# A change to a kernel

A Trainium2 kernel in Tile. Each change is traced through the code before it is run; then its result is given, and at the end why.

## The inputs

The reference program's inputs, by name, type and shape:

~~~text
x: float32 [3327, 1024]
adj: float32 [3327, 3327]
L0_gnn_adj_scaling_factor: float32 []
L0_gnn_weight: float32 [1024, 1024]
L0_gnn_wgt_alpha: float32 []
L0_gnn_act_alpha: float32 []
L0_gnn_act_alpha2: float32 []
L1_gnn_W: float32 [8, 1024, 64]
L1_gnn_a1: float32 [8, 64]
L1_gnn_a2: float32 [8, 64]
L1_gnn_W1: float32 [256, 512]
L1_gnn_b1: float32 [256]
L1_gnn_W2: float32 [256, 256]
L1_gnn_b2: float32 [256]
L1_gnn_W3: float32 [512, 256]
L1_gnn_b3: float32 [512]
L1_gnn_W4: float32 [1024, 512]
L1_gnn_b4: float32 [1024]
~~~

## The kernel

This version passes the check below.

~~~python
from contextlib import ExitStack
import concourse.bass as bass
import concourse.tile as tile
from concourse import mybir
from concourse._compat import with_exitstack
from concourse.masks import make_identity
F32 = mybir.dt.float32
BF16 = mybir.dt.bfloat16
AF = mybir.ActivationFunctionType
ALU = mybir.AluOpType
AX = mybir.AxisListType
PSUM = bass.MemoryType.PSUM
DRAM = bass.MemoryType.DRAM
P = 128
N = 3327
T = (N + P - 1) // P
NP = T * P
F = 1024
KF = F // P
FC = F // 512
NH = 8
HD = 64
EMB = NH * HD
HG = 4
D1, D2, D3 = 256, 256, 512
EPS = 1e-5
SLOPE = 0.2
NEG = -(2.0**53)
LOWEST = -3.0e38
ROUND = 12582912.0
QA = 15.0
QW = 7.0
def rows_of(t):
    return min(P, N - t * P)
@with_exitstack
def two_layer_kernel(
    ctx: ExitStack,
    tc: tile.TileContext,
    x: bass.AP,
    adj: bass.AP,
    adj_t: bass.AP,
    asf: bass.AP,
    w0: bass.AP,
    wgt_alpha: bass.AP,
    act_alpha: bass.AP,
    act_alpha2: bass.AP,
    w_heads: bass.AP,
    a1: bass.AP,
    a2: bass.AP,
    w1t: bass.AP,
    b1: bass.AP,
    w2t: bass.AP,
    b2: bass.AP,
    w3t: bass.AP,
    b3: bass.AP,
    w4t: bass.AP,
    b4: bass.AP,
    out: bass.AP,
):
    nc = tc.nc
    const = ctx.enter_context(tc.tile_pool(name="const", bufs=1))
    dram = ctx.enter_context(tc.tile_pool(name="dram", bufs=1, space=DRAM))
    small = ctx.enter_context(tc.tile_pool(name="small", bufs=4))
    ident = const.tile([P, P], F32, name="ident")
    make_identity(nc, ident)
    ident_b = const.tile([P, P], BF16, name="ident_b")
    nc.vector.tensor_copy(ident_b, ident)
    ones = const.tile([P, P], F32, name="ones")
    nc.gpsimd.memset(ones, 1.0)
    x1_d = dram.tile([N, F], F32, name="x1_d")
    wh_d = dram.tile([N, EMB], F32, name="wh_d")
    enc_d = dram.tile([N, EMB], F32, name="enc_d")
    src_all = const.tile([P, T, NH], F32, name="src_all")
    dst_all = const.tile([P, T, NH], F32, name="dst_all")
    def scalar(ap, name):
        t = const.tile([P, 1], F32, name=name)
        nc.sync.dma_start(t, ap.rearrange("(o d) -> o d", o=1).to_broadcast([P, 1]))
        return t
    def reciprocal(t, name):
        r = const.tile([P, 1], F32, name=name)
        nc.vector.reciprocal(r, t)
        return r
    def scaled(t, c, name):
        r = const.tile([P, 1], F32, name=name)
        nc.vector.tensor_scalar(r, t, c, None, ALU.mult)
        return r
    asf_t = scalar(asf, "asf_t")
    wa_t = scalar(wgt_alpha, "wa_t")
    aa_t = scalar(act_alpha, "aa_t")
    aa2_t = scalar(act_alpha2, "aa2_t")
    r_asf = reciprocal(asf_t, "r_asf")
    r_wa = reciprocal(wa_t, "r_wa")
    r_aa = reciprocal(aa_t, "r_aa")
    r_aa2 = reciprocal(aa2_t, "r_aa2")
    act_delta = scaled(aa_t, 1.0 / QA, "act_delta")
    wgt_delta = scaled(wa_t, 1.0 / QW, "wgt_delta")
    sup_delta = scaled(aa2_t, 1.0 / QA, "sup_delta")
    def inverse_std(var, n, eps, tag):
        v = small.tile([P, 1], F32, tag=f"{tag}v", name=f"{tag}v")
        nc.vector.tensor_scalar(v[:n], var, eps, None, ALU.add)
        s = small.tile([P, 1], F32, tag=f"{tag}s", name=f"{tag}s")
        nc.scalar.activation(s[:n], v[:n], AF.Sqrt)
        r = small.tile([P, 1], F32, tag=f"{tag}r", name=f"{tag}r")
        nc.vector.reciprocal(r[:n], s[:n])
        q = small.tile([P, 1], F32, tag=f"{tag}q", name=f"{tag}q")
        nc.vector.scalar_tensor_tensor(q[:n], v[:n], r[:n], s[:n], ALU.mult, ALU.add)
        nc.vector.tensor_scalar(q[:n], q[:n], 0.5, None, ALU.mult)
        nc.vector.reciprocal(r[:n], q[:n])
        return r
    def normalised(dst, src, n):
        stats = small.tile([P, FC, 6], F32, tag="stats", name="stats")
        for c in range(FC):
            nc.vector.bn_stats(stats[:n, c, :], src[:n, c * 512 : (c + 1) * 512])
        mv = small.tile([P, 2], F32, tag="mv", name="mv")
        nc.vector.bn_aggr(mv[:n], stats[:n].rearrange("p c s -> p (c s)"))
        r = inverse_std(mv[:n, 1:2], n, EPS, "ln")
        nc.vector.tensor_scalar(dst[:n], src[:n], mv[:n, 0:1], r[:n], ALU.subtract, ALU.mult)
    with tc.tile_pool(name="supp", bufs=1) as supp:
        s_int = supp.tile([P, T, F], F32, name="s_int")
        with tc.tile_pool(name="wq", bufs=1) as wqp, tc.tile_pool(
            name="s1", bufs=2
        ) as s1, tc.tile_pool(name="s1_tp", bufs=2, space=PSUM) as tp_ps, tc.tile_pool(
            name="s1_mm", bufs=2, space=PSUM
        ) as mm_ps:
            w = wqp.tile([P, KF, F], F32, name="w")
            for k in range(KF):
                nc.sync.dma_start(w[:, k, :], w0[k * P : (k + 1) * P, :])
            w_int = wqp.tile([P, KF, F], BF16, name="w_int")
            def total(parts, tag):
                col = small.tile([P, 1], F32, tag=f"{tag}c", name=f"{tag}c")
                nc.vector.tensor_reduce(col, parts, AX.X, ALU.add)
                ps = mm_ps.tile([P, F], F32, tag="mm", name=f"{tag}p")
                nc.tensor.matmul(ps[:, 0:1], ones, col, start=True, stop=True)
                return ps[:, 0:1]
            sums = small.tile([P, KF], F32, name="sums")
            nc.vector.tensor_reduce(sums, w, AX.X, ALU.add)
            mean = small.tile([P, 1], F32, name="mean")
            nc.vector.tensor_scalar(mean, total(sums, "wm"), 1.0 / (F * F), None, ALU.mult)
            squares = small.tile([P, KF], F32, name="squares")
            for k in range(KF):
                nc.vector.tensor_scalar(w[:, k, :], w[:, k, :], mean, None, ALU.subtract)
                sq = s1.tile([P, F], F32, tag="ws", name="sq")
                nc.scalar.activation(sq, w[:, k, :], AF.Square, accum_out=squares[:, k : k + 1])
            var = small.tile([P, 1], F32, name="var")
            nc.vector.tensor_scalar(var, total(squares, "wv"), 1.0 / (F * F - 1), None, ALU.mult)
            r_std = inverse_std(var, P, 0.0, "w")
            for k in range(KF):
                wk = w[:, k, :]
                nc.vector.tensor_scalar(wk, wk, r_std, r_wa, ALU.mult, ALU.mult)
                nc.vector.tensor_scalar(wk, wk, 1.0, -1.0, ALU.min, ALU.max)
                nc.vector.tensor_scalar(wk, wk, QW, ROUND, ALU.mult, ALU.add)
                nc.scalar.activation(w_int[:, k, :], wk, AF.Copy, bias=-ROUND)
            for t in range(T):
                n = rows_of(t)
                xt = s1.tile([P, F], F32, name="xt", bufs=3)
                nc.sync.dma_start(xt[:n], x[t * P : t * P + n, :])
                normalised(xt, xt, n)
                nc.vector.tensor_scalar(xt[:n], xt[:n], 0.0, r_aa[:n], ALU.max, ALU.mult)
                nc.vector.tensor_scalar(xt[:n], xt[:n], 1.0, QA, ALU.min, ALU.mult)
                xq = s1.tile([P, F], BF16, name="xq")
                nc.vector.tensor_scalar(xq[:n], xt[:n], ROUND, -ROUND, ALU.add, ALU.add)
                tp = tp_ps.tile([P, KF, P], BF16, name="tp")
                for k in range(KF):
                    nc.tensor.transpose(tp[:, k, :n], xq[:n, k * P : (k + 1) * P], ident_b[:n, :n])
                xqt = s1.tile([P, KF, P], BF16, name="xqt")
                nc.scalar.copy(xqt[:, :, :n], tp[:, :, :n])
                mm = mm_ps.tile([P, F], F32, tag="mm", name="mm")
                for c in range(FC):
                    for k in range(KF):
                        nc.tensor.matmul(
                            mm[:n, c * 512 : (c + 1) * 512],
                            xqt[:, k, :n],
                            w_int[:, k, c * 512 : (c + 1) * 512],
                            start=(k == 0),
                            stop=(k == KF - 1),
                        )
                st = s_int[:n, t, :]
                nc.scalar.activation(st, mm[:n], AF.Copy, scale=act_delta[:n])
                nc.vector.tensor_scalar(st, st, wgt_delta[:n], 0.0, ALU.mult, ALU.max)
                nc.vector.tensor_scalar(st, st, r_aa2[:n], 1.0, ALU.mult, ALU.min)
                nc.vector.tensor_scalar(st, st, QA, ROUND, ALU.mult, ALU.add)
                nc.scalar.activation(st, st, AF.Copy, bias=-ROUND)
        with tc.tile_pool(name="wh", bufs=1) as whp, tc.tile_pool(
            name="at", bufs=2
        ) as atp, tc.tile_pool(name="s2", bufs=2) as s2, tc.tile_pool(
            name="s2_mm", bufs=2, space=PSUM
        ) as mm_ps, tc.tile_pool(name="s2_tp", bufs=2, space=PSUM) as tp_ps, tc.tile_pool(
            name="s2_wh", bufs=2, space=PSUM
        ) as wh_ps:
            whead = whp.tile([P, KF, EMB], F32, name="whead")
            nc.sync.dma_start(whead, w_heads.rearrange("(k p) e -> p k e", p=P))
            a1_t = whp.tile([P, EMB], F32, name="a1_t")
            nc.sync.dma_start(a1_t, a1.partition_broadcast(P))
            a2_t = whp.tile([P, EMB], F32, name="a2_t")
            nc.sync.dma_start(a2_t, a2.partition_broadcast(P))
            def heads(t, h):
                n = rows_of(t)
                ht = s2.tile([P, KF, P], F32, name="ht", bufs=1)
                for g in range(KF // 4):
                    tp = tp_ps.tile([P, 4, P], F32, name="tp2")
                    for q in range(4):
                        k = 4 * g + q
                        nc.tensor.transpose(tp[:, q, :n], h[:n, k * P : (k + 1) * P], ident[:n, :n])
                    nc.scalar.activation(ht[:, 4 * g : 4 * g + 4, :n], tp[:, :, :n], AF.Relu)
                whm = wh_ps.tile([P, EMB], F32, name="whm")
                for k in range(KF):
                    nc.tensor.matmul(
                        whm[:n], ht[:, k, :n], whead[:, k, :], start=(k == 0), stop=(k == KF - 1)
                    )
                wht = s2.tile([P, EMB], F32, name="wht")
                nc.scalar.copy(wht[:n], whm[:n])
                nc.gpsimd.dma_start(wh_d[t * P : t * P + n, :], wht[:n])
                for a_t, e_all in ((a1_t, src_all), (a2_t, dst_all)):
                    prod = s2.tile([P, EMB], F32, name="prod")
                    nc.vector.tensor_tensor(prod[:n], wht[:n], a_t[:n], ALU.mult)
                    nc.vector.tensor_reduce(
                        e_all[:n, t, :], prod[:n].rearrange("p (h d) -> p h d", d=HD), AX.X, ALU.add
                    )
            before = None
            for t in range(T):
                n = rows_of(t)
                at = atp.tile([P, T, P], F32, name="at")
                nc.sync.dma_start(at, adj_t[t])
                xt = s2.tile([P, F], F32, name="xt2")
                nc.sync.dma_start(xt[:n], x[t * P : t * P + n, :])
                mm = mm_ps.tile([P, F], F32, name="mm2")
                for j in range(T):
                    m = rows_of(j)
                    for c in range(FC):
                        nc.tensor.matmul(
                            mm[:n, c * 512 : (c + 1) * 512],
                            at[:m, j, :n],
                            s_int[:m, j, c * 512 : (c + 1) * 512],
                            start=(j == 0),
                            stop=(j == T - 1),
                        )
                y = s2.tile([P, F], F32, name="y")
                nc.scalar.activation(y[:n], mm[:n], AF.Copy, scale=r_asf[:n])
                nc.vector.tensor_scalar(y[:n], y[:n], asf_t[:n], sup_delta[:n], ALU.mult, ALU.mult)
                nc.vector.tensor_tensor(xt[:n], xt[:n], y[:n], ALU.add)
                nc.gpsimd.dma_start(x1_d[t * P : t * P + n, :], xt[:n])
                normalised(y, xt, n)
                if before is not None:
                    heads(*before)
                before = (t, y)
            heads(*before)
    with tc.tile_pool(name="rows", bufs=1) as rowp, tc.tile_pool(
        name="whg", bufs=1
    ) as whgp, tc.tile_pool(name="adjp", bufs=2) as adjp, tc.tile_pool(
        name="zp", bufs=3
    ) as zp, tc.tile_pool(name="ptp", bufs=4) as ptp, tc.tile_pool(
        name="s3", bufs=2
    ) as s3, tc.tile_pool(name="s3_tp", bufs=4, space=PSUM) as tp_ps, tc.tile_pool(
        name="s3_h", bufs=2, space=PSUM
    ) as h_ps:
        chunks = [range(c, min(c + 4, T)) for c in range(0, T, 4)]
        ones_row = const.tile([P, T, HG], F32, name="ones_row")
        nc.gpsimd.memset(ones_row, 1.0)
        def head_rows(g):
            dst = rowp.tile([P, HG, NP], F32, name="dst")
            for t in range(T):
                n = rows_of(t)
                diag = s3.tile([P, HG, P], F32, name="diag")
                for h in range(HG):
                    e = dst_all[:n, t, g * HG + h : g * HG + h + 1]
                    nc.vector.tensor_scalar(diag[:n, h, :], ident[:n], e, None, ALU.mult)
                ps = tp_ps.tile([P, HG, P], F32, tag="tp", name="dst_ps")
                nc.tensor.matmul(ps, ones[:n], diag[:n], start=True, stop=True)
                nc.scalar.copy(dst[:, :, t * P : (t + 1) * P], ps)
            return dst
        def head_features(g):
            whg = whgp.tile([P, T, HG, HD + 1], F32, name="whg")
            cols = slice(g * HG * HD, (g + 1) * HG * HD)
            nc.vector.memset(whg[:, T - 1], 0.0)
            for h in range(HG):
                c = slice(g * HG * HD + h * HD, g * HG * HD + (h + 1) * HD)
                nc.sync.dma_start(
                    whg[:, : T - 1, h, :HD],
                    wh_d[: (T - 1) * P, c].rearrange("(t p) d -> p t d", p=P),
                )
            n = rows_of(T - 1)
            nc.sync.dma_start(
                whg[:n, T - 1, :, :HD],
                wh_d[(T - 1) * P :, cols].rearrange("p (h d) -> p h d", d=HD),
            )
            nc.vector.tensor_copy(whg[:, : T - 1, :, HD], ones_row[:, : T - 1])
            nc.vector.tensor_copy(whg[:n, T - 1, :, HD], ones_row[:n, T - 1])
            return whg
        def softmax(t, g, h, mask, dst):
            n = rows_of(t)
            src = src_all[:n, t, g * HG + h : g * HG + h + 1]
            z = zp.tile([P, NP], F32, name="z")
            top = small.tile([P, 1], F32, name="top")
            nc.vector.tensor_tensor_reduce(
                z[:n], mask[:n], dst[:n, h, :], 1.0, LOWEST, ALU.add, ALU.max, top[:n]
            )
            low = small.tile([P, 1], F32, name="low")
            nc.vector.tensor_scalar(low[:n], top[:n], src, -1.0, ALU.add, ALU.mult)
            nc.vector.scalar_tensor_tensor(low[:n], low[:n], SLOPE, low[:n], ALU.mult, ALU.min)
            nc.scalar.activation(z[:n], z[:n], AF.Identity, bias=src)
            nc.vector.scalar_tensor_tensor(z[:n], z[:n], SLOPE, z[:n], ALU.mult, ALU.max)
            nc.scalar.activation(z[:n], z[:n], AF.Exp, bias=low[:n])
            return z
        def finish(t, g, hp):
            n = rows_of(t)
            rs = small.tile([P, HG, 1], F32, name="rs")
            nc.vector.reciprocal(rs[:n], hp[:n, :, HD : HD + 1])
            ht = s3.tile([P, HG, HD], F32, name="ht3")
            for h in range(HG):
                nc.vector.tensor_scalar(ht[:n, h], hp[:n, h, :HD], rs[:n, h], None, ALU.mult)
            ex = s3.tile([P, HG, HD], F32, name="ex")
            nc.vector.tensor_scalar(ex[:n], ht[:n], 0.0, None, ALU.min)
            nc.scalar.activation(ex[:n], ex[:n], AF.Exp)
            nc.vector.scalar_tensor_tensor(ht[:n], ex[:n], -1.0, ht[:n], ALU.add, ALU.max)
            nc.gpsimd.dma_start(
                enc_d[t * P : t * P + n, g * HG * HD : (g + 1) * HG * HD],
                ht[:n].rearrange("p h d -> p (h d)"),
            )
        for g in range(NH // HG):
            dst = head_rows(g)
            whg = head_features(g)
            waiting = []
            def weigh(t, h, chunk, pt, hp):
                n = rows_of(t)
                for q, j in enumerate(chunk):
                    nc.tensor.matmul(
                        hp[:n, h, :],
                        pt[:, q, :n],
                        whg[:, j, h, :],
                        start=(j == 0),
                        stop=(j == T - 1),
                    )
                if h == HG - 1 and chunk[-1] == T - 1:
                    finish(t, g, hp)
            for t in range(T):
                n = rows_of(t)
                mask = adjp.tile([P, NP], F32, name="mask")
                nc.sync.dma_start(mask[:n], adj[t * P : t * P + n, :])
                nc.vector.tensor_scalar(mask[:n], mask[:n], 0.0, NEG, ALU.is_le, ALU.mult)
                hp = h_ps.tile([P, HG, HD + 1], F32, name="hp")
                for h in range(HG):
                    z = softmax(t, g, h, mask, dst)
                    for i, chunk in enumerate(chunks):
                        m = len(chunk)
                        tp = tp_ps.tile([P, 4, P], F32, tag="tp", name="tp3")
                        for q, j in enumerate(chunk):
                            nc.tensor.transpose(
                                tp[:, q, :n], z[:n, j * P : (j + 1) * P], ident[:n, :n]
                            )
                        pt = ptp.tile([P, 4, P], F32, name="pt")
                        if i % 2:
                            nc.vector.tensor_copy(pt[:, :m, :n], tp[:, :m, :n])
                        else:
                            nc.scalar.copy(pt[:, :m, :n], tp[:, :m, :n])
                        waiting.append((t, h, chunk, pt, hp))
                        if len(waiting) > 2:
                            weigh(*waiting.pop(0))
            for step in waiting:
                weigh(*step)
    with tc.tile_pool(name="mw", bufs=1) as mw, tc.tile_pool(name="s4", bufs=2) as s4, tc.tile_pool(
        name="s4_ps", bufs=4, space=PSUM
    ) as ps_p, tc.tile_pool(name="s4_o", bufs=2, space=PSUM) as o_ps:
        def weight(ap, k, m, name):
            wt = mw.tile([P, k, m], F32, name=name)
            nc.sync.dma_start(wt, ap.rearrange("(k p) m -> p k m", p=P))
            return wt
        def bias(ap, m, name):
            bt = mw.tile([P, m], F32, name=name)
            with nc.allow_non_contiguous_dma(reason="a bias of a few hundred elements"):
                nc.sync.dma_start(bt, ap.rearrange("(m p) -> p m", p=P))
            return bt
        w1, bb1 = weight(w1t, EMB // P, D1, "w1"), bias(b1, D1 // P, "bb1")
        w2, bb2 = weight(w2t, D1 // P, D2, "w2"), bias(b2, D2 // P, "bb2")
        w3, bb3 = weight(w3t, D2 // P, D3, "w3"), bias(b3, D3 // P, "bb3")
        w4 = weight(w4t, D3 // P, F, "w4")
        bb4 = mw.tile([P, F], F32, name="bb4")
        nc.sync.dma_start(bb4, b4.partition_broadcast(P))
        def dense(xt, k_n, wt, bt, m_n, cols, tag):
            yt = s4.tile([P, m_n, 512], F32, tag=tag, name=tag)
            for m in range(m_n):
                ps = ps_p.tile([P, 512], F32, tag="ps", name=f"{tag}_ps")
                for k in range(k_n):
                    nc.tensor.matmul(
                        ps[:, :cols],
                        wt[:, k, m * P : (m + 1) * P],
                        xt[:, k, :cols],
                        start=(k == 0),
                        stop=(k == k_n - 1),
                    )
                nc.scalar.activation(
                    yt[:, m, :cols], ps[:, :cols], AF.Relu, bias=bt[:, m : m + 1]
                )
            return yt
        for t0 in range(0, T, 4):
            tiles = range(t0, min(t0 + 4, T))
            cols = sum(rows_of(t) for t in tiles)
            enc = s4.tile([P, 4, EMB], F32, name="enc")
            x1 = s4.tile([P, 4, F], F32, name="x1")
            for q, t in enumerate(tiles):
                n = rows_of(t)
                nc.sync.dma_start(enc[:n, q, :], enc_d[t * P : t * P + n, :])
                nc.sync.dma_start(x1[:n, q, :], x1_d[t * P : t * P + n, :])
            enct = s4.tile([P, EMB // P, 512], F32, name="enct")
            for k in range(EMB // P):
                tp = ps_p.tile([P, 512], F32, tag="ps", name="tp4")
                for q, t in enumerate(tiles):
                    n = rows_of(t)
                    nc.tensor.transpose(
                        tp[:, q * P : q * P + n], enc[:n, q, k * P : (k + 1) * P], ident[:n, :n]
                    )
                nc.vector.tensor_copy(enct[:, k, :cols], tp[:, :cols])
            h1 = dense(enct, EMB // P, w1, bb1, D1 // P, cols, "h1")
            h2 = dense(h1, D1 // P, w2, bb2, D2 // P, cols, "h2")
            h3 = dense(h2, D2 // P, w3, bb3, D3 // P, cols, "h3")
            for q, t in enumerate(tiles):
                n = rows_of(t)
                ps = o_ps.tile([P, F], F32, name="o")
                for c in range(FC):
                    for k in range(D3 // P):
                        nc.tensor.matmul(
                            ps[:n, c * 512 : (c + 1) * 512],
                            h3[:, k, q * P : q * P + n],
                            w4[:, k, c * 512 : (c + 1) * 512],
                            start=(k == 0),
                            stop=(k == D3 // P - 1),
                        )
                yo = s4.tile([P, F], F32, name="yo")
                nc.vector.tensor_tensor(yo[:n], ps[:n], bb4[:n], ALU.add)
                nc.vector.tensor_tensor(yo[:n], yo[:n], x1[:n, q, :], ALU.add)
                nc.gpsimd.dma_start(out[t * P : t * P + n, :], yo[:n])
def kernel(**inputs):
    import numpy as np
    import concourse.bacc as bacc
    from concourse.bass_utils import run_bass_kernel_spmd
    a = {name: np.asarray(v) for name, v in inputs.items()}
    adj_t = np.pad(a["adj"].T, ((0, NP - N), (0, NP - N)))
    given = {
        "x": a["x"],
        "adj": np.pad(a["adj"], ((0, 0), (0, NP - N))),
        "adj_t": adj_t.reshape(T, P, T, P).transpose(2, 1, 0, 3),
        "asf": a["L0_gnn_adj_scaling_factor"].reshape(1),
        "w0": a["L0_gnn_weight"],
        "wgt_alpha": a["L0_gnn_wgt_alpha"].reshape(1),
        "act_alpha": a["L0_gnn_act_alpha"].reshape(1),
        "act_alpha2": a["L0_gnn_act_alpha2"].reshape(1),
        "w_heads": a["L1_gnn_W"].transpose(1, 0, 2).reshape(F, EMB),
        "a1": a["L1_gnn_a1"].reshape(EMB),
        "a2": a["L1_gnn_a2"].reshape(EMB),
        "w1t": a["L1_gnn_W1"].T,
        "b1": a["L1_gnn_b1"],
        "w2t": a["L1_gnn_W2"].T,
        "b2": a["L1_gnn_b2"],
        "w3t": a["L1_gnn_W3"].T,
        "b3": a["L1_gnn_b3"],
        "w4t": a["L1_gnn_W4"].T,
        "b4": a["L1_gnn_b4"],
    }
    nc = bacc.Bacc("TRN2", target_bir_lowering=False, num_devices=1)
    arrays, args = {}, []
    for name, v in given.items():
        v = np.ascontiguousarray(v)
        arrays[f"in_{name}"] = v
        args.append(
            nc.dram_tensor(f"in_{name}", v.shape, mybir.dt.from_np(v.dtype), kind="ExternalInput").ap()
        )
    args.append(nc.dram_tensor("out_0", (N, F), F32, kind="ExternalOutput").ap())
    with tile.TileContext(nc) as tc:
        two_layer_kernel(tc, *args)
    return run_bass_kernel_spmd(nc, [arrays], core_ids=[0]).results[0]["out_0"]
~~~

## The check

Each version is built for the chip and then run in the instruction-level simulator with its race detector on. The run must end, and the outputs must be finite and agree with the reference within bounds. A version can fail by a data race, a semaphore race, a deadlock, NaN or inf, wrong values, a read of memory that it has not written, or a refusal by the build. The simulator fills memory that was never written with NaN and refuses most reads of bytes that still belong to an earlier tile. Tile gives a tile its slot at its first write; tiles of one tag take their slots in the order in which the code first writes them, while other ready work may be reordered; a deadlock over slots is found when the kernel is built.

## Change 1, to the kernel above

~~~diff
--- before.py
+++ after.py
@@ -6,6 +6,8 @@
 from concourse.masks import make_identity
 F32 = mybir.dt.float32
 BF16 = mybir.dt.bfloat16
+F32R = mybir.dt.float32r
+U8 = mybir.dt.uint8
 AF = mybir.ActivationFunctionType
 ALU = mybir.AluOpType
 AX = mybir.AxisListType
@@ -15,21 +17,23 @@
 N = 3327
 T = (N + P - 1) // P
 NP = T * P
+TH = T // 2
 F = 1024
 KF = F // P
 FC = F // 512
 NH = 8
 HD = 64
 EMB = NH * HD
-HG = 4
+HC = HD + 1
+HW = 4 * HC
+NPAIR = NH // 2
 D1, D2, D3 = 256, 256, 512
 EPS = 1e-5
 SLOPE = 0.2
-NEG = -(2.0**53)
-LOWEST = -3.0e38
 ROUND = 12582912.0
 QA = 15.0
 QW = 7.0
+SUBS = [range(0, 7), range(7, 13), range(13, 20), range(20, 26)]
 def rows_of(t):
     return min(P, N - t * P)
 @with_exitstack
@@ -68,10 +72,13 @@
     ones = const.tile([P, P], F32, name="ones")
     nc.gpsimd.memset(ones, 1.0)
     x1_d = dram.tile([N, F], F32, name="x1_d")
-    wh_d = dram.tile([N, EMB], F32, name="wh_d")
+    mask_d = dram.tile([T, P, T, P], U8, name="mask_d")
+    feat_d = dram.tile([NH, T, P, HW], F32, name="feat_d")
+    dsum_d = dram.tile([NPAIR, T, P, HW], F32, name="dsum_d")
+    src_d = dram.tile([NH, NP], F32, name="src_d")
     enc_d = dram.tile([N, EMB], F32, name="enc_d")
-    src_all = const.tile([P, T, NH], F32, name="src_all")
-    dst_all = const.tile([P, T, NH], F32, name="dst_all")
+    ndst = const.tile([P, T, NH], F32, name="ndst")
+    ratio = const.tile([P, T, NH], F32, name="ratio")
     def scalar(ap, name):
         t = const.tile([P, 1], F32, name=name)
         nc.sync.dma_start(t, ap.rearrange("(o d) -> o d", o=1).to_broadcast([P, 1]))
@@ -197,7 +204,7 @@
                 n = rows_of(t)
                 ht = s2.tile([P, KF, P], F32, name="ht", bufs=1)
                 for g in range(KF // 4):
-                    tp = tp_ps.tile([P, 4, P], F32, name="tp2")
+                    tp = tp_ps.tile([P, 4, P], F32, tag="tp2", name="tp2")
                     for q in range(4):
                         k = 4 * g + q
                         nc.tensor.transpose(tp[:, q, :n], h[:n, k * P : (k + 1) * P], ident[:n, :n])
@@ -209,18 +216,58 @@
                     )
                 wht = s2.tile([P, EMB], F32, name="wht")
                 nc.scalar.copy(wht[:n], whm[:n])
-                nc.gpsimd.dma_start(wh_d[t * P : t * P + n, :], wht[:n])
-                for a_t, e_all in ((a1_t, src_all), (a2_t, dst_all)):
-                    prod = s2.tile([P, EMB], F32, name="prod")
+                src = small.tile([P, NH], F32, name="src")
+                if n < P:
+                    nc.vector.memset(src, 0.0)
+                dst = small.tile([P, NH], F32, name="dst")
+                for a_t, e in ((a1_t, src), (a2_t, dst)):
+                    prod = s2.tile([P, EMB], F32, name="prod", bufs=1)
                     nc.vector.tensor_tensor(prod[:n], wht[:n], a_t[:n], ALU.mult)
                     nc.vector.tensor_reduce(
-                        e_all[:n, t, :], prod[:n].rearrange("p (h d) -> p h d", d=HD), AX.X, ALU.add
-                    )
+                        e[:n], prod[:n].rearrange("p (h d) -> p h d", d=HD), AX.X, ALU.add
+                    )
+                nc.vector.tensor_scalar(ndst[:n, t], dst[:n], -1.0, None, ALU.mult)
+                nc.scalar.activation(ratio[:, t], src, AF.Exp, scale=1.0 - SLOPE)
+                sp = tp_ps.tile([P, 4, P], F32, tag="tp2", name="sp")
+                nc.tensor.transpose(sp[:NH, 0, :], src, ident)
+                srct = s2.tile([NH, P], F32, name="srct")
+                nc.scalar.copy(srct, sp[:NH, 0, :])
+                nc.gpsimd.dma_start(src_d[:, t * P : (t + 1) * P], srct)
+                ft = s2.tile([P, NH, 2, HC], F32, name="ft", bufs=1)
+                wh3 = wht.rearrange("p (h d) -> p h d", d=HD)
+                for q, slope in enumerate((1.0, SLOPE)):
+                    nc.scalar.activation(ft[:n, :, q, HD], dst[:n], AF.Exp, scale=slope)
+                    nc.vector.tensor_tensor(
+                        ft[:n, :, q, :HD],
+                        wh3[:n],
+                        ft[:n, :, q, HD:].to_broadcast([n, NH, HD]),
+                        ALU.mult,
+                    )
+                fw = s2.tile([P, NH, 2, 2 * HC], F32R, name="fw", bufs=1)
+                f2 = ft.rearrange("p h q c -> p h (q c)")
+                nc.scalar.copy(fw[:n, :, 0], f2[:n])
+                nc.vector.tensor_tensor(fw[:n, :, 1], f2[:n], fw[:n, :, 0].bitcast(F32), ALU.subtract)
+                dw = s2.tile([P, NPAIR, 2, 2, HC], F32R, name="dw", bufs=1)
+                for q in range(2):
+                    nc.scalar.copy(
+                        dw[:n, :, q],
+                        fw[:n, :, q, HC:].bitcast(F32).rearrange("p (g e) c -> p g e c", e=2),
+                    )
+                nc.gpsimd.dma_start(
+                    feat_d[:, t, :n].rearrange("h p c -> p h c"), fw[:n].rearrange("p h q c -> p h (q c)")
+                )
+                nc.gpsimd.dma_start(
+                    dsum_d[:, t, :n].rearrange("g p c -> p g c"),
+                    dw[:n].bitcast(F32).rearrange("p g q e c -> p g (q e c)"),
+                )
             before = None
             for t in range(T):
                 n = rows_of(t)
                 at = atp.tile([P, T, P], F32, name="at")
                 nc.sync.dma_start(at, adj_t[t])
+                mk = s2.tile([P, T, P], U8, name="mk")
+                nc.gpsimd.tensor_scalar(mk, at, 0.0, None, ALU.is_gt)
+                nc.gpsimd.dma_start(mask_d[t], mk)
                 xt = s2.tile([P, F], F32, name="xt2")
                 nc.sync.dma_start(xt[:n], x[t * P : t * P + n, :])
                 mm = mm_ps.tile([P, F], F32, name="mm2")
@@ -244,119 +291,128 @@
                     heads(*before)
                 before = (t, y)
             heads(*before)
-    with tc.tile_pool(name="rows", bufs=1) as rowp, tc.tile_pool(
-        name="whg", bufs=1
-    ) as whgp, tc.tile_pool(name="adjp", bufs=2) as adjp, tc.tile_pool(
-        name="zp", bufs=3
-    ) as zp, tc.tile_pool(name="ptp", bufs=4) as ptp, tc.tile_pool(
-        name="s3", bufs=2
-    ) as s3, tc.tile_pool(name="s3_tp", bufs=4, space=PSUM) as tp_ps, tc.tile_pool(
-        name="s3_h", bufs=2, space=PSUM
-    ) as h_ps:
-        chunks = [range(c, min(c + 4, T)) for c in range(0, T, 4)]
-        ones_row = const.tile([P, T, HG], F32, name="ones_row")
-        nc.gpsimd.memset(ones_row, 1.0)
-        def head_rows(g):
-            dst = rowp.tile([P, HG, NP], F32, name="dst")
-            for t in range(T):
-                n = rows_of(t)
-                diag = s3.tile([P, HG, P], F32, name="diag")
-                for h in range(HG):
-                    e = dst_all[:n, t, g * HG + h : g * HG + h + 1]
-                    nc.vector.tensor_scalar(diag[:n, h, :], ident[:n], e, None, ALU.mult)
-                ps = tp_ps.tile([P, HG, P], F32, tag="tp", name="dst_ps")
-                nc.tensor.matmul(ps, ones[:n], diag[:n], start=True, stop=True)
-                nc.scalar.copy(dst[:, :, t * P : (t + 1) * P], ps)
-            return dst
-        def head_features(g):
-            whg = whgp.tile([P, T, HG, HD + 1], F32, name="whg")
-            cols = slice(g * HG * HD, (g + 1) * HG * HD)
-            nc.vector.memset(whg[:, T - 1], 0.0)
-            for h in range(HG):
-                c = slice(g * HG * HD + h * HD, g * HG * HD + (h + 1) * HD)
-                nc.sync.dma_start(
-                    whg[:, : T - 1, h, :HD],
-                    wh_d[: (T - 1) * P, c].rearrange("(t p) d -> p t d", p=P),
+    with tc.tile_pool(name="mask", bufs=1) as maskp, tc.tile_pool(
+        name="fw", bufs=3
+    ) as fwp, tc.tile_pool(name="mf", bufs=2) as mfp, tc.tile_pool(name="md", bufs=2) as mdp, tc.tile_pool(
+        name="sel", bufs=4
+    ) as selp, tc.tile_pool(name="s3", bufs=1) as s3, tc.tile_pool(
+        name="s3_acc", bufs=7, space=PSUM
+    ) as acc_ps, tc.tile_pool(name="s3_m", bufs=1, space=PSUM) as m_ps:
+        def features(ap):
+            f = fwp.tile([P, T, HW], F32R, tag="f", name="f")
+            last = rows_of(T - 1)
+            nc.sync.dma_start(f[:, : T - 1].bitcast(F32), ap[: T - 1].rearrange("t p c -> p t c"))
+            nc.sync.dma_start(f[:last, T - 1].bitcast(F32), ap[T - 1, :last])
+            return f
+        def all_edges(g, blocks, masks):
+            dw = features(dsum_d[g])
+            parts = mdp.tile([P, len(blocks), 2, 2 * HC], F32, tag="parts", name="parts", bufs=1)
+            md = mdp.tile([P, len(blocks), 2 * HC], F32, tag="md", name="md")
+            state = {}
+            def step(i, j):
+                if j % TH == 0:
+                    state["mf"] = mfp.tile([P, TH, P], F32R, tag="mf", name="mf")
+                    nc.scalar.copy(state["mf"], masks[i][:, j : j + TH, :])
+                if j == 0:
+                    state["ps"] = m_ps.tile([P, 2, 2 * HC], F32, tag="mps", name="mps")
+                m = rows_of(j)
+                nc.tensor.matmul(
+                    state["ps"].rearrange("p q c -> p (q c)"),
+                    state["mf"][:m, j % TH, :],
+                    dw[:m, j, :],
+                    start=(j == 0),
+                    stop=(j == T - 1),
                 )
-            n = rows_of(T - 1)
+                if j == T - 1:
+                    nc.scalar.copy(parts[:, i], state["ps"])
+                    if i == len(blocks) - 1:
+                        nc.vector.tensor_tensor(md, parts[:, :, 0], parts[:, :, 1], ALU.add)
+            steps = [(lambda i=i, j=j: step(i, j)) for i in range(len(blocks)) for j in range(T)]
+            return md, steps
+        def attend(h, f, sub, mask, md):
+            nb = len(sub)
+            lo_i = sub[0] * P
+            srow = s3.tile([P, 7, P], F32, tag="srow", name="srow", bufs=2)
             nc.sync.dma_start(
-                whg[:n, T - 1, :, :HD],
-                wh_d[(T - 1) * P :, cols].rearrange("p (h d) -> p h d", d=HD),
+                srow[:, :nb].rearrange("p b i -> p (b i)"),
+                src_d[h, lo_i : lo_i + nb * P].partition_broadcast(P),
             )
-            nc.vector.tensor_copy(whg[:, : T - 1, :, HD], ones_row[:, : T - 1])
-            nc.vector.tensor_copy(whg[:n, T - 1, :, HD], ones_row[:n, T - 1])
-            return whg
-        def softmax(t, g, h, mask, dst):
-            n = rows_of(t)
-            src = src_all[:n, t, g * HG + h : g * HG + h + 1]
-            z = zp.tile([P, NP], F32, name="z")
-            top = small.tile([P, 1], F32, name="top")
-            nc.vector.tensor_tensor_reduce(
-                z[:n], mask[:n], dst[:n, h, :], 1.0, LOWEST, ALU.add, ALU.max, top[:n]
+            accs = [acc_ps.tile([P, HW], F32, tag="acc", name="acc") for _ in sub]
+            for j in range(T):
+                m = rows_of(j)
+                sel = selp.tile([P, 7, P], F32R, tag="sel", name="sel")
+                nc.vector.scalar_tensor_tensor(
+                    sel[:m, :nb],
+                    srow[:m, :nb],
+                    ndst[:m, j, h : h + 1],
+                    mask[:m, :, j, :],
+                    ALU.is_gt,
+                    ALU.mult,
+                )
+                for b in range(nb):
+                    nc.tensor.matmul(
+                        accs[b], sel[:m, b, :], f[:m, j, :], start=(j == 0), stop=(j == T - 1)
+                    )
+                yield
+            xs = s3.tile([P, 7, 2, 2 * HC], F32, tag="xs", name="xs")
+            for b in range(nb):
+                nc.scalar.copy(xs[:, b], accs[b].rearrange("p (q c) -> p q c", q=2))
+            su = s3.tile([P, 7, 2, HC], F32, tag="su", name="su", bufs=2)
+            s2d = su.rearrange("p b q c -> p b (q c)")
+            nc.vector.tensor_tensor(s2d[:, :nb], xs[:, :nb, 0], xs[:, :nb, 1], ALU.add)
+            up, dn = su[:, :nb, 0], su[:, :nb, 1]
+            rt = ratio[:, sub[0] : sub[0] + nb, h : h + 1]
+            nc.vector.tensor_tensor(up, up, rt.to_broadcast([P, nb, HC]), ALU.mult)
+            nc.vector.tensor_tensor(dn, md, dn, ALU.subtract)
+            nc.vector.tensor_tensor(up, up, dn, ALU.add)
+            rs = small.tile([P, 7, 1], F32, tag="rs", name="rs")
+            nc.vector.reciprocal(rs[:, :nb], up[:, :, HD:])
+            ht = s3.tile([P, 7, HD], F32, tag="ht3", name="ht3", bufs=2)
+            nc.vector.tensor_tensor(
+                ht[:, :nb], up[:, :, :HD], rs[:, :nb].to_broadcast([P, nb, HD]), ALU.mult
             )
-            low = small.tile([P, 1], F32, name="low")
-            nc.vector.tensor_scalar(low[:n], top[:n], src, -1.0, ALU.add, ALU.mult)
-            nc.vector.scalar_tensor_tensor(low[:n], low[:n], SLOPE, low[:n], ALU.mult, ALU.min)
-            nc.scalar.activation(z[:n], z[:n], AF.Identity, bias=src)
-            nc.vector.scalar_tensor_tensor(z[:n], z[:n], SLOPE, z[:n], ALU.mult, ALU.max)
-            nc.scalar.activation(z[:n], z[:n], AF.Exp, bias=low[:n])
-            return z
-        def finish(t, g, hp):
-            n = rows_of(t)
-            rs = small.tile([P, HG, 1], F32, name="rs")
-            nc.vector.reciprocal(rs[:n], hp[:n, :, HD : HD + 1])
-            ht = s3.tile([P, HG, HD], F32, name="ht3")
-            for h in range(HG):
-                nc.vector.tensor_scalar(ht[:n, h], hp[:n, h, :HD], rs[:n, h], None, ALU.mult)
-            ex = s3.tile([P, HG, HD], F32, name="ex")
-            nc.vector.tensor_scalar(ex[:n], ht[:n], 0.0, None, ALU.min)
-            nc.scalar.activation(ex[:n], ex[:n], AF.Exp)
-            nc.vector.scalar_tensor_tensor(ht[:n], ex[:n], -1.0, ht[:n], ALU.add, ALU.max)
+            ex = s3.tile([P, 7, HD], F32, tag="ex", name="ex")
+            nc.vector.tensor_scalar(ex[:, :nb], ht[:, :nb], 0.0, None, ALU.min)
+            nc.scalar.activation(ex[:, :nb], ex[:, :nb], AF.Exp)
+            nc.vector.scalar_tensor_tensor(ht[:, :nb], ex[:, :nb], -1.0, ht[:, :nb], ALU.add, ALU.max)
+            full = nb if sub[-1] < T - 1 else nb - 1
+            cols = slice(h * HD, (h + 1) * HD)
             nc.gpsimd.dma_start(
-                enc_d[t * P : t * P + n, g * HG * HD : (g + 1) * HG * HD],
-                ht[:n].rearrange("p h d -> p (h d)"),
+                enc_d[lo_i : lo_i + full * P, cols].rearrange("(b p) d -> p b d", p=P), ht[:, :full]
             )
-        for g in range(NH // HG):
-            dst = head_rows(g)
-            whg = head_features(g)
-            waiting = []
-            def weigh(t, h, chunk, pt, hp):
-                n = rows_of(t)
-                for q, j in enumerate(chunk):
-                    nc.tensor.matmul(
-                        hp[:n, h, :],
-                        pt[:, q, :n],
-                        whg[:, j, h, :],
-                        start=(j == 0),
-                        stop=(j == T - 1),
-                    )
-                if h == HG - 1 and chunk[-1] == T - 1:
-                    finish(t, g, hp)
-            for t in range(T):
-                n = rows_of(t)
-                mask = adjp.tile([P, NP], F32, name="mask")
-                nc.sync.dma_start(mask[:n], adj[t * P : t * P + n, :])
-                nc.vector.tensor_scalar(mask[:n], mask[:n], 0.0, NEG, ALU.is_le, ALU.mult)
-                hp = h_ps.tile([P, HG, HD + 1], F32, name="hp")
-                for h in range(HG):
-                    z = softmax(t, g, h, mask, dst)
-                    for i, chunk in enumerate(chunks):
-                        m = len(chunk)
-                        tp = tp_ps.tile([P, 4, P], F32, tag="tp", name="tp3")
-                        for q, j in enumerate(chunk):
-                            nc.tensor.transpose(
-                                tp[:, q, :n], z[:n, j * P : (j + 1) * P], ident[:n, :n]
-                            )
-                        pt = ptp.tile([P, 4, P], F32, name="pt")
-                        if i % 2:
-                            nc.vector.tensor_copy(pt[:, :m, :n], tp[:, :m, :n])
-                        else:
-                            nc.scalar.copy(pt[:, :m, :n], tp[:, :m, :n])
-                        waiting.append((t, h, chunk, pt, hp))
-                        if len(waiting) > 2:
-                            weigh(*waiting.pop(0))
-            for step in waiting:
-                weigh(*step)
+            if full < nb:
+                n = rows_of(T - 1)
+                nc.gpsimd.dma_start(enc_d[lo_i + full * P :, cols], ht[:n, full])
+        for c in range(2):
+            subs = SUBS[2 * c : 2 * c + 2]
+            blocks = [t for sub in subs for t in sub]
+            first = blocks[0]
+            masks = []
+            for sub in subs:
+                mask = maskp.tile([P, len(sub), T, P], U8, tag=f"mask{len(sub)}", name="mask")
+                for b, t in enumerate(sub):
+                    nc.sync.dma_start(mask[:, b], mask_d[t])
+                masks.append(mask)
+            by_block = [mask[:, b] for mask, sub in zip(masks, subs) for b in range(len(sub))]
+            md, steps = all_edges(0, blocks, by_block)
+            for step in steps:
+                step()
+            for g in range(NPAIR):
+                after = all_edges(g + 1, blocks, by_block) if g + 1 < NPAIR else (None, [])
+                pending = list(after[1])
+                n_steps, done, taken = 2 * 2 * T, 0, 0
+                for e in range(2):
+                    h = 2 * g + e
+                    f = features(feat_d[h])
+                    for sub, mask in zip(subs, masks):
+                        r = slice(sub[0] - first, sub[0] - first + len(sub))
+                        for _ in attend(h, f, sub, mask, md[:, r, e * HC : (e + 1) * HC]):
+                            done += 1
+                            upto = len(pending) * done // n_steps
+                            for step in pending[taken:upto]:
+                                step()
+                            taken = upto
+                md = after[0]
     with tc.tile_pool(name="mw", bufs=1) as mw, tc.tile_pool(name="s4", bufs=2) as s4, tc.tile_pool(
         name="s4_ps", bufs=4, space=PSUM
     ) as ps_p, tc.tile_pool(name="s4_o", bufs=2, space=PSUM) as o_ps:
~~~

### Trace

1. The hunks, in order.
- Header: adds F32R, U8, TH=13, HC=65, HW=260, NPAIR=4 and SUBS (7, 6, 7, 6 blocks); drops HG, NEG and LOWEST.
- DRAM and const: `mask_d`, `feat_d`, `dsum_d` and `src_d` replace `wh_d`; `ndst` and `ratio` replace `src_all` and `dst_all`.
- `heads`: tag "tp2" is now shared with `sp`; new tiles `src`, `dst`, `srct`, `ft`, `fw`, `dw`; four new stores.
- Stage 2 loop: `mk` is made on gpsimd and stored to `mask_d[t]`.
- Stage 3 is rewritten: tags mask7, mask6, f, mf, parts, md, sel, srow, xs, su, ht3 and ex; PSUM tags acc (7) and mps (1).

2. Does the algebra match the old softmax? For s+d>0 the weight is exp(s+d), otherwise exp(0.2(s+d)). Dividing by exp(0.2s) gives exp(0.8s)·exp(d), or exp(0.2d). `ratio` is `AF.Exp, scale=1.0 - SLOPE`, and `ft` holds exp(d) and exp(0.2d), each also multiplied by the features. `sel` is (srow > -dst)·mask. `md - dn` gives the unselected part at slope 0.2. The forms agree wherever a row has a neighbour. The old code had a finite answer for an empty row; the new one divides by a sum. Step 8 takes this up.

3. Layouts. `adj_t[t]` is [j within block, j block, i], so `mk` has j on partitions, and `mask[:m, :, j, :]` has shape [m, nb, 128], matching `sel`. `fw` is [head, hi/lo, 130], so an accumulator row is (q, slope, c), 260 columns or 1040 bytes: one bank. `dw` is [pair, hi/lo, e, 65], and `md[:, r, e * HC : (e + 1) * HC]` picks head e. For the last sub, lo_i=2560 and full=5; the tail writes rows 3200..3326, which is 127 rows. These indices close.

4. Are all bytes written before they are read? In block 25, n=127. `feat_d[:, t, :n]` leaves row 127 unwritten, and `features` reads `ap[T - 1, :last]`, also 127 rows. Every matmul of stage 3 takes `[:m]`. `src` gets a memset when n < P before its full-height Exp and transpose, so `ratio[127, 25]`=exp(0)=1. `mk` covers all 128 partitions, with host-padded zeros in `at`. `xs`, `su` and `ht` are read only up to nb. No unwritten read is found.

5. Slots and order. In PSUM, stage 2 uses 4 banks for mm2, 2 for tp2 and 2 for whm, which is 8; stage 3 uses 7+1. Could the f tag, with three slots, block? First writes are dw0, dw1, f(h0), f(h1): the fourth takes dw0's slot after its completed steps. dw2 follows after all dw1 steps: n_steps = 104 equals 2 heads × 2 subs × 26 yields, so `upto` reaches len(pending)=338 at the last yield. The tail of that last attend still reads the old md, and md has two slots. mask7 and mask6 are reused at c=1, after every c=0 reader in code order. mps is reused only after `nc.scalar.copy(parts[:, i], state["ps"])`. No reverse wait is found. Tile also serialises same-bank accesses of two engines.

6. SBUF in bytes, each tile rounded to 32. Const is 512+256+512+832+832+11·32=3296. Small is 640·4=2560.
- Stage 2: s_int 106496, whp 20480, at 26624. s2 is ht 4096, wht 4096, prod 2048, srct 1024, ft 4160, fw 8320, dw 4160, mk 6656, xt2 8192, y 8192 = 50944. The total is 210400.
- Stage 3: masks 23296+19968=43264; f 3·27040=81120; mf 13312; parts 13536; md 13568; sel 14336; srow 7168; xs 7296; su 7296; ht3 3584; ex 1792. That is 206272, and 212128 with const and small.

The Trainium skill's SBUF page gives 224−16, about 208 KiB usable. Stage 2 leaves about 2,400 and stage 3 leaves about 700. Both fit on this count; any hidden reserve above that margin would break stage 3.

7. Operand legality. gpsimd touches only SBUF in `nc.gpsimd.tensor_scalar(mk, at, ...)`. `sp` is evacuated by scalar. The fw store goes through gpsimd, where even a cast is allowed; the sync loads bitcast the destination to F32, so no cast runs on HWDGE. Matmul operands are both F32R, with 260 moving columns. The bytes in `f` were rounded by the F32R writes of `fw` and `dw`, but arrive by DMA under an F32 name; whether the builder wants an F32R producer, the Trainium skill does not say. That leaves an open risk, not a finding. The hi/lo split keeps precision.

8. What happens on the padded row i=127 of block 25? `adj_t` is padded with zeros, so column 127 of `mask_d[25]` is 0 for every j. In `attend` with sub=range(20,26), b=5:
- `sel[:, 5, 127]` = (0 > -dst)·0 = 0 for all 26 j, so partition 127 of accs[5] is 0 in all 260 columns.
- `state["mf"]` column 127 is also 0, so `md[127, 12, :]` = 0.
- `xs` and `su` are 0; `up` = 0·ratio = 0·1 = 0; `dn` = 0−0 = 0; `up` = 0+0 = 0.
- `nc.vector.reciprocal(rs[:, :nb], up[:, :, HD:])` runs on all 128 partitions, so rs[127, 5] = 1/0 = inf.
- `rs[:, :nb].to_broadcast([P, nb, HD])` times zero gives NaN in ht3[127, 5, :].

The operands carry no `[:n]` and the zero denominator has no guard. The removed `finish` took `rs[:n], hp[:n, ...]`, so this row was never divided. The event repeats for all eight heads and does not depend on schedule.

9. Does it reach the output? `nc.gpsimd.dma_start(enc_d[lo_i + full * P :, cols], ht[:n, full])` stores 127 partitions, so partition 127 is left behind; the other stores take only full blocks. The output stays clean of this row. The inf and NaN are intermediate values. Whether real rows could also be empty depends on adj, which is not printed.

10. Correction to step 2: the equivalence also assumes that exp without max subtraction does not overflow. Layer-normalised inputs make that plausible, but the weights are not printed.

11. Weighing. Races, slots, indices and written bytes close. The space margin is thin but positive, and the F32R load is open. The one certain irregularity is the reciprocal of exact zero at partition 127 of block 25, inf and then NaN on every schedule. It is discarded before DRAM, so the version passes if only the outputs are inspected and fails if non-finite values are caught in flight. The forecast is a non-finite value on the way, met at `nc.vector.reciprocal(rs[:, :nb], ...)` in the sub range(20,26), with a pass as the main alternative.

Verdict before the run: it produces NaN or inf (chance of passing: 45 in 100).

### Result

The version produced NaN or inf.

~~~text
NonfiniteError: rs_12046 has 64 nonfinite elements, 0.13020833333333331%
~~~

## Trying a fix

Step 8 found it: the reciprocal of zero at partition 127 of block 25. The 64 elements are its `rs` value broadcast over HD; 64 over 0.1302 percent gives 49152 = 128·6·64, the six-block operand. A floor above zero on the denominator must precede the reciprocal.

~~~diff
--- before.py
+++ after.py
@@ -366,4 +366,5 @@
             nc.vector.tensor_tensor(dn, md, dn, ALU.subtract)
             nc.vector.tensor_tensor(up, up, dn, ALU.add)
+            nc.vector.tensor_scalar(up[:, :, HD:], up[:, :, HD:], 1e-30, None, ALU.max)
             rs = small.tile([P, 7, 1], F32, tag="rs", name="rs")
             nc.vector.reciprocal(rs[:, :nb], up[:, :, HD:])
~~~

The padded row's denominator becomes 1e-30, its reciprocal about 1e30, and zero features times that stay zero. Real rows have sums of exponentials far above the floor, so they keep their values; only one bad row showed, so no real row of that sub was empty. No tile or byte is added. The remaining risk is wrong values or a race in the heads and final stage not reached before, which weighs little. Chance of passing: 86 in 100.

The patched version passed the check.

The run confirms that a nonzero denominator ends the fault and that nothing behind it fails; the patched version was not run on a chip. The patch only quiets the check: as long as no real row's denominator lies below the floor, the stored rows are the same without it. The size 128·6·64 fits the sub range(7, 13) too; it is the code that makes the zero in block 25 certain, so the try's inference about real rows holds only if the message is from range(20, 26). The patch gives up a warning: the floor covers every row, so a real row with a zero denominator would now yield a finite value unnoticed. No printed line shows a second place to mend.

## Why change 1 failed

The deciding rule, that a nonfinite intermediate fails when it is read, even where it is never stored, comes from the message. Before the change these lines were protected by `rs[:n], hp[:n, ...]` in `finish`, which kept the division to real rows.

A chip's output would not be harmed: the value stays in its own partition, and `ht[:n, full]` stores only 127 rows.

On a chip. Only the checker objects to this; by the code and the pages no harm to the result on a chip follows (not run).

The trace in hindsight. Step 8 decided it, and step 9 rightly kept the value out of the output.

Step 11 is likely off on the place: "met at `nc.vector.reciprocal(rs[:, :nb], ...)`". That write has 768 elements and one inf; the message's count fits the broadcast read of `rs` in the multiply that follows. The cause is unchanged.

Step 1 miscounts the stores in `heads`: the diff adds three there, to `src_d`, `feat_d` and `dsum_d`; the fourth, to `mask_d[t]`, stands in the stage 2 loop. Nothing later rests on that count.

The byte totals of step 6 recount to 210400 and 212128, and the 338 and 104 of step 5 hold.

The patched version's pass settles, for the check, the thin space margin of step 6, the F32R load of step 7 and the overflow of step 10. On the empty real rows of step 9 it shows only that the outputs agree within bounds, since the floor would keep such a row finite.

To carry over. When a rewrite drops `[:n]` and computes whole tiles, follow the zero-padded row to every reciprocal: a row that is never stored still fails a check on intermediate values if its denominator is exactly zero and the reciprocal is read.
